# A change to a kernel

A Trainium2 kernel in Tile for eight cores. Each change is traced through the code before it is run; then its result is given, and at the end why.

## The inputs

From the reference program:

~~~python
kernel_name = 'mk_vit_tower_postln_d1_tok_img256_r4_887709'
~~~

The reference program's inputs, by name, type and shape, before any split over the cores:

~~~text
x: bfloat16 [4, 64, 128, 64]
L0_tok_W: bfloat16 [64, 1152]
L0_attn_Wq: bfloat16 [64, 64]
L0_attn_bq: bfloat16 [64]
L0_attn_Wk: bfloat16 [64, 64]
L0_attn_bk: bfloat16 [64]
L0_attn_Wv: bfloat16 [64, 64]
L0_attn_bv: bfloat16 [64]
L0_ffn_Wq_pk: bfloat16 [64, 512]
L0_ffn_pk_keys: bfloat16 [2, 64, 8, 32]
L0_ffn_Wq: bfloat16 [64, 512]
L0_ffn_keys_table: bfloat16 [32768, 64]
L0_ffn_values_table: bfloat16 [32768, 64]
L0_ffn_Wo: bfloat16 [512, 64]
~~~

## The kernel

This version passes the check below.

~~~python
import numpy as np
import ml_dtypes
import concourse.bass as bass
from concourse import mybir
DT = mybir.dt
A = mybir.AluOpType
AF = mybir.ActivationFunctionType
AX = mybir.AxisListType
F32, F16, BF = DT.float32, DT.float16, DT.bfloat16
NEG = -1e30
EPS_SEL = 2.0 ** -10
CUT = 40.0
ALL = ("core_a", "core_b", "hbm")
RG = [list(range(8))]
def input_shard_spec():
    return {
        "x": (("core_a", "core_b"), None, None, None),
        "L0_ffn_pk_keys": (None, None, ALL, None),
        "L0_ffn_Wq": (None, ALL),
        "L0_ffn_keys_table": (ALL, None),
        "L0_ffn_values_table": (ALL, None),
        "L0_ffn_Wo": (ALL, None),
    }
def _consts():
    k = np.arange(9)[:, None]
    p = np.arange(16)[None]
    ang = 2 * np.pi * k * p / 16
    dft = np.concatenate([np.cos(ang), -np.sin(ang)]) / 4.0
    dft[np.abs(dft) < 1e-12] = 0.0
    i = np.arange(128)
    ident = np.eye(128, dtype=np.float32)
    m_qk = np.where(i[None, :] <= i[:, None], 0.0, NEG)
    m_kq = np.where(i[:, None] <= i[None, :], 0.0, NEG)
    sq = np.concatenate([ident, m_qk, m_kq], axis=1).astype(ml_dtypes.bfloat16)
    off = np.stack([np.full(128, NEG), np.zeros(128)]).astype(np.float32)
    return dft.astype(np.float16), sq, off
def kernel(tc, ins, outs):
    nc = tc.nc
    V, S, G, PE = nc.vector, nc.scalar, nc.gpsimd, nc.tensor
    dft_np, sq_np, off_np = _consts()
    dft_d = nc.inline_tensor(dft_np, name="c_dft")
    sq_d = nc.inline_tensor(sq_np, name="c_sq")
    off_d = nc.inline_tensor(off_np, name="c_off")
    pid = nc.partition_id()
    half = pid % 2
    from contextlib import ExitStack
    with ExitStack() as st:
        cp = st.enter_context(tc.tile_pool(name="const", bufs=1))
        wp = st.enter_context(tc.tile_pool(name="work", bufs=2))
        psx = st.enter_context(tc.tile_pool(name="psx", bufs=3, space=bass.MemoryType.PSUM))
        psm = st.enter_context(tc.tile_pool(name="psm", bufs=3, space=bass.MemoryType.PSUM))
        psk = st.enter_context(tc.tile_pool(name="psk", bufs=2, space=bass.MemoryType.PSUM))
        pso = psm
        def ptile(name):
            return psm.tile([128, 512], F32, name=name, tag="m")
        xf = cp.tile([128, 72, 64], BF, name="xf")
        wtok = cp.tile([18, 64, 2, 64], BF, name="wtok")
        dft = cp.tile([18, 16], F16, name="dft")
        x = ins["x"]
        nc.sync.dma_start(out=wtok[:, :, 0, :], in_=ins["L0_tok_W"].rearrange("d (q c) -> q d c", c=64))
        nc.scalar.dma_start(out=dft[:], in_=dft_d[:, :])
        nc.sync.dma_start(out=xf[0:64, :, :], in_=x[0, :, 0:72, :])
        nc.sync.dma_start(out=xf[64:128, 0:64, :], in_=x[0, :, 64:128, :])
        sq = cp.tile([128, 384], BF, name="sq")
        nc.scalar.dma_start(out=sq[:], in_=sq_d[:, :])
        ident, m_qk, m_kq = sq[:, 0:128], sq[:, 128:256], sq[:, 256:384]
        wqa = cp.tile([128, 64], BF, name="wqa")
        wka = cp.tile([128, 64], BF, name="wka")
        wva = cp.tile([128, 65], BF, name="wva")
        for t in (wqa, wka, wva):
            V.memset(t[:], 0.0)
        V.memset(wva[64:65, 64:65], 1.0)
        for t, w, b in ((wqa, "Wq", "bq"), (wka, "Wk", "bk"), (wva, "Wv", "bv")):
            nc.scalar.dma_start(out=t[0:64, 0:64], in_=ins["L0_attn_" + w][:, :])
        for t, w, b in ((wqa, "Wq", "bq"), (wka, "Wk", "bk"), (wva, "Wv", "bv")):
            nc.sync.dma_start(out=t[64:65, 0:64], in_=ins["L0_attn_" + b][:].unsqueeze(0))
        kin = cp.tile([128, 64], BF, name="kin")
        V.memset(kin[:], 0.0)
        for p in range(2):
            nc.sync.dma_start(out=kin[64 * p:64 * p + 64, 32 * p:32 * p + 32],
                              in_=ins["L0_ffn_pk_keys"][p, :, 0, :])
        offv = cp.tile([128, 1], F32, name="offv")
        nc.sync.dma_start(out=offv[:], in_=off_d[bass.ds(half, 1), :].rearrange("a p -> p a"))
        wx = cp.tile([64, 128], BF, name="wx")
        for p in range(2):
            nc.sync.dma_start(out=wx[:, p * 32:p * 32 + 32],
                              in_=ins["L0_ffn_Wq_pk"][:, bass.ds(pid * 32 + p * 256, 32)])
        nc.sync.dma_start(out=wx[:, 64:128], in_=ins["L0_ffn_Wq"][:, :])
        wo = cp.tile([128, 64], BF, name="wo")
        V.memset(wo[64:128, :], 0.0)
        nc.sync.dma_start(out=wo[0:64, :], in_=ins["L0_ffn_Wo"][:, :])
        tab = cp.tile([128, 32, 128], BF, name="tab")
        nc.sync.dma_start(out=tab[:, :, 0:64], in_=ins["L0_ffn_values_table"].rearrange("(c p) d -> p c d", p=128))
        nc.sync.dma_start(out=tab[:, :, 64:128], in_=ins["L0_ffn_keys_table"].rearrange("(c p) d -> p c d", p=128))
        wz = cp.tile([128, 512], BF, name="wz")
        V.memset(wz[:], 0.0)
        ones = cp.tile([128, 128], BF, name="ones")
        V.memset(ones[:], 1.0)
        act0 = cp.tile([128, 1], F32, name="act0")
        S.activation(act0[:], wz[:, 0:1], AF.Exp)
        ps_w = ptile("ps_w")
        for i in range(16):
            PE.matmul(ps_w[:], wz[:, 0:128], wz[:], start=True, stop=True)
        h0s = cp.tile([128, 1024], F16, name="h0s")
        V.memset(h0s[64:128, :], 1.0)
        q1 = cp.tile([128, 512], F16, name="q1")
        V.memset(q1[64:128, :], 0.0)
        k1 = cp.tile([128, 1024], F16, name="k1")
        V.memset(k1[64:128, :], 1.0)
        neghalf = cp.tile([128, 4], F32, name="neghalf")
        G.memset(neghalf[:], -0.5)
        kaug = cp.tile([128, 64, 64], BF, name="kaug")
        kaf = kaug[:].rearrange("q a b -> q (a b)")
        G.memset(kaf[64:128, :], 1.0)
        qg = [cp.tile([128, 512], F16, name=f"qg{i}") for i in range(3)]
        for t in qg:
            G.memset(t[64:128, :], 0.0)
        vt = [cp.tile([128, 512], BF, name=f"vt{i}") for i in range(2)]
        for t in vt:
            G.memset(t[64:128, :], 0.0)
        qa = cp.tile([128, 4096], F16, name="qa")
        kx = cp.tile([128, 4096], F16, name="kx")
        vwa = cp.tile([128, 32, 65], F16, name="vwa")
        kbd = cp.tile([128, 128], BF, name="kbd")
        G.memset(kbd[:], 0.0)
        G.memset(vwa[:, :, 64:65], 1.0)
        G.memset(qa[0:64, :], 0.0)
        G.memset(kx[0:64, :], 1.0)
        ps_ma = psx.tile([128, 32, 16], F32, name="ps_ma", tag="x")
        ps_mb = psx.tile([128, 32, 16], F32, name="ps_mb", tag="x")
        for g in range(4):
            gs = slice(g * 16, g * 16 + 16)
            V.tensor_copy(wtok[:, gs, 1, :], wtok[:, gs, 0, :])
            for d in range(g * 16, g * 16 + 16):
                PE.matmul((ps_ma if d < 32 else ps_mb)[:, d % 32, :], wtok[:, d, :, :].rearrange("q u c -> q (u c)"), dft[:],
                          start=True, stop=True)
        m16 = cp.tile([128, 16, 64], F16, name="m16")
        S.copy(m16[:, :, 0:32], ps_ma[:].rearrange("q d p -> q p d"))
        V.tensor_copy(m16[:, :, 32:64], ps_mb[:].rearrange("q d p -> q p d"))
        V.tensor_copy(xf[64:128, 64:72, :], xf[64:128, 63:64, :].broadcast_to([64, 8, 64]))
        xv = xf[:].rearrange("q (n p) v -> q n p v", p=8)
        ps_l, ps_u = ptile("ps_l"), ptile("ps_u")
        for p in range(16):
            n0, pp = (0, p) if p < 8 else (1, p - 8)
            for u, ps in ((0, ps_l), (1, ps_u)):
                PE.matmul(ps[0:64, :], m16[64 * u:64 * u + 64, p, :],
                          xv[64 * u:64 * u + 64, n0:n0 + 8, pp, :].rearrange("q n v -> q v n"),
                          start=(p == 0), stop=(p == 15))
        h0v = h0s[0:64, :].rearrange("q (h v n) -> q h v n", h=2, n=16)
        for hf in range(2):
            vs = bass.ds(half * 32, 32) if hf == 0 else bass.ds(32 - half * 32, 32)
            for u, ps in ((0, ps_l), (1, ps_u)):
                src = ps[0:64, :].rearrange("q (v n) -> q v n", n=8)[:, vs, :]
                dst = h0v[:, hf, :, 8 * u:8 * u + 8]
                V.tensor_copy(dst, src)
        ps = ptile("ps_kt")
        PE.matmul(ps[0:64, 0:128], kin[:], ident, start=True, stop=True)
        S.copy(kbd[0:64, :], ps[0:64, 0:128])
        G.tensor_copy(kaug[0:32, :, :], kbd[0:32, 0:64].unsqueeze(1).broadcast_to([32, 64, 64]))
        G.tensor_copy(kaug[32:64, :, :], kbd[32:64, 64:128].unsqueeze(2).broadcast_to([32, 64, 64]))
        ps = ptile("ps_q")
        PE.matmul(ps[0:64, :], wqa[:], h0s[:, 0:512], start=True, stop=True)
        S.mul(q1[0:64, :], ps[0:64, :], 0.125)
        for i in range(2):
            ps = psx.tile([128, 512], F32, name="ps_k", tag="x")
            PE.matmul(ps[0:64, :], wka[:], h0s[:, i * 512:i * 512 + 512], start=True, stop=True)
            (S.copy if i else V.tensor_copy)(k1[0:64, i * 512:i * 512 + 512], ps[0:64, :])
        v1 = cp.tile([128, 8, 65], F16, name="v1")
        h0t = cp.tile([128, 4, 64], F32, name="h0t")
        def layernorm(z, out_of, n):
            st6 = wp.tile([128, 4, 6], F32, name="st6", tag="st6")
            mv = wp.tile([128, 4, 2], F32, name="mv", tag="mv")
            rstd = wp.tile([128, 4], F32, name="rstd", tag="rstd")
            for i in range(n):
                V.bn_stats(st6[:, i, :], z[:, i, :])
            for i in range(n):
                V.bn_aggr(mv[:, i, :], st6[:, i, :])
            V.tensor_scalar(rstd[:, 0:n], mv[:, 0:n, 1], 1e-5, None, A.add)
            G.tensor_tensor(out=rstd[:, 0:n], in0=rstd[:, 0:n], in1=neghalf[:, 0:n], op=A.pow)
            yield
            for i in range(n):
                V.tensor_scalar(out_of(i), z[:, i, :], mv[:, i, 0:1], rstd[:, i:i + 1], A.subtract, A.mult)
        hall = [cp.tile([64, 8, 256], F16, name=f"hall{i}") for i in range(2)]
        def attn1(hq):
            c0, tiles = 256 * hq, (2 * hq, 2 * hq + 1)
            mx = cp.tile([128, 2, 2], F32, name=f"mx1{hq}")
            for k, i in enumerate(tiles):
                w = (i + 1) * 128
                ps = psx.tile([128, 512], F32, name="ps_s", tag="x")
                PE.matmul(ps[:, w - 128:w], ident, m_qk, start=True, stop=True)
                PE.matmul(ps[:, 0:w], q1[:, i * 128:i * 128 + 128], k1[:, 0:w], start=False, stop=True, skip_group_check=True)
                V.tensor_reduce(mx[:, k, 0:1], ps[:, 0:w], axis=AX.X, op=A.max)
                ps = psx.tile([128, 512], F32, name="ps_s", tag="x")
                PE.matmul(ps[:], q1[:, i * 128:i * 128 + 128], k1[:, 512:1024], start=True, stop=True)
                V.tensor_reduce(mx[:, k, 1:2], ps[:], axis=AX.X, op=A.max)
            yield
            mxo = cp.tile([128, 2], F32, name=f"mxo1{hq}")
            V.scalar_tensor_tensor(out=mxo[:], in0=mx[:, :, 1], scalar=offv[:, 0:1], in1=mx[:, :, 0], op0=A.add, op1=A.max)
            nmx = cp.tile([128, 2], BF, name=f"nmx1{hq}")
            V.tensor_scalar(nmx[:], mxo[:], -1.0, None, A.mult)
            ps = ptile("ps_row")
            for k in range(2):
                PE.matmul(ps[64:65, k * 128:k * 128 + 128], nmx[:, k:k + 1], ident, start=True, stop=True)
            S.copy(q1[64:65, c0:c0 + 256], ps[64:65, 0:256])
            yield
            groups = [(4, 5), (6, 7), (0, 1), (2, 3)][:3 + hq]
            probs = []
            for grp in groups:
                ps = ptile("ps_st")
                pt = wp.tile([128, 512], F16, name="pt", tag="pt", bufs=6)
                off = 0
                for kb in grp:
                    lo = max(kb * 128 - c0, 0) if kb < 4 else 0
                    diag = kb in tiles
                    n = 256 - lo
                    if diag:
                        PE.matmul(ps[:, off:off + 128], ident, m_kq, start=True, stop=True)
                    PE.matmul(ps[:, off:off + n], k1[:, kb * 128:kb * 128 + 128], q1[:, c0 + lo:c0 + 256],
                              start=not diag, stop=True, skip_group_check=True)
                    probs.append((kb, lo, off, pt))
                    off += n
                S.activation(pt[:, 0:off], ps[:, 0:off], AF.Exp, bias=(offv[:, 0:1] if grp[0] >= 4 else 0.0))
            yield
            po = pso.tile([128, 2, 65], F32, name="po1", tag="m")
            first = True
            for kb, lo, o, pt in probs:
                for k in range(lo // 128, 2):
                    PE.matmul(po[:, k, :], pt[:, o + k * 128 - lo:o + k * 128 - lo + 128], v1[:, kb, :],
                              start=first, stop=True, skip_group_check=True)
                    first = False
            yield
            rs = cp.tile([128, 2], F32, name=f"rs1{hq}")
            V.reciprocal(rs[:], po[:, :, 64])
            z1 = cp.tile([128, 2, 64], F32, name=f"z1{hq}")
            for k in range(2):
                V.scalar_tensor_tensor(out=z1[:, k, :], in0=po[:, k, 0:64], scalar=rs[:, k:k + 1], in1=h0t[:, tiles[k], :],
                                       op0=A.mult, op1=A.add)
            h16 = cp.tile([128, 2, 64], F16, name=f"h16{hq}")
            for _ in layernorm(z1[:], lambda k: h16[:, k, :], 2):
                pass
            yield
            ht = cp.tile([64, 256], F16, name=f"ht{hq}")
            ps = ptile("ps_ht")
            for k in range(2):
                PE.matmul(ps[0:64, k * 128:k * 128 + 128], h16[:, k, :], ident, start=True, stop=True)
            V.tensor_copy(ht[:], ps[0:64, 0:256])
            with tc.collective(replica_groups=RG, shared_outs=[hall[hq][:]], sems=1) as cc:
                (recv,) = cc.sems
                cc.remote_dma_broadcast_einops(hall[hq][:], ht[:], remote_sem=recv, repeat="R p f -> S p R f")
                cc.wait_inc(recv, 16, acquire=[hall[hq][:]])
            yield
        def values1():
            for g in range(2):
                ps = ptile("ps_v")
                pv = ps[:, 0:260].rearrange("q (a b) -> q a b", b=65)
                for i in range(4):
                    t = g * 4 + i
                    PE.matmul(pv[:, i, :], h0s[:, t * 128:t * 128 + 128], wva[:], start=True, stop=True)
                S.copy(v1[:, g * 4:g * 4 + 4, :], pv)
            ps = ptile("ps_h0t")
            ph = ps[:, 0:256].rearrange("q (a b) -> q a b", b=64)
            for i in range(4):
                PE.matmul(ph[:, i, :], h0s[0:64, i * 128:i * 128 + 128], ident[0:64, 0:64], start=True, stop=True)
            S.copy(h0t[:], ph)
        ET = mybir.EngineType
        a0, a1 = attn1(0), attn1(1)
        pe_order = ExitStack()
        pe_order.enter_context(tc.manual_schedule(engines={ET.PE}))
        next(a0)
        values1()
        next(a0)
        next(a0)
        next(a0)
        next(a0)
        next(a1)
        next(a0)
        next(a1)
        next(a1)
        wx_s = cp.tile([64, 128], BF, name="wx_s")
        V.tensor_copy(wx_s[:, 0:64], wx[:, 0:64])
        V.tensor_scalar(wx_s[:, 64:128], wx[:, 64:128], 0.125, None, A.mult)
        part = cp.tile([128, 4, 512], F16, name="part")
        hres = cp.tile([64, 4, 128], F16, name="hres")
        zbs, rzs = {}, {}
        crow = nc.dram_tensor("crow", [8, 8, 128], F16)
        mrow = nc.dram_tensor("mrow", [16, 4, 128], F16)
        zrow = nc.dram_tensor("zrow", [8, 4, 128], F32)
        def front(r, i0=0, n=4):
            qr = qg[r % 3]
            if i0 == 0:
                rzs[r] = wp.tile([128, 4], F32, name="rz", tag="rz", bufs=4)
            ca, cb = i0 * 128, (i0 + n) * 128
            ps = ptile("ps_qp")
            for c in range(ca, cb, 256):
                PE.matmul(ps[:, c:c + 256], wx_s[:], hall[c // 256][:, r, :], start=True, stop=True)
            yield
            S.copy(qr[0:64, ca:cb], ps[0:64, ca:cb])
            S.copy(qa[64:128, r * 512 + ca:r * 512 + cb], ps[64:128, ca:cb])
            yield
            ps = ptile("ps_s2")
            for i in range(n):
                c0 = (i0 + i) * 128
                PE.matmul(ps[:, i * 128:i * 128 + 128], qr[:, c0:c0 + 128], kbd[:], start=True, stop=True)
            yield
            sv = ps[:].rearrange("q (a b) -> q a b", b=128)
            if r > 0:
                ss = wp.tile([128, 4, 128], F32, name="ss", tag="ss")
                S.copy(ss[:], sv)
                sv = ss[:]
                yield
            t16 = wp.tile([128, 4, 2, 16], F32, name="t16", tag="t16")
            for i in range(n):
                src = [sv[:, i, p * 64:p * 64 + 64] for p in range(2)]
                s2 = [wp.tile([128, 64], F32, name="s2", tag="s2", bufs=8) for _ in range(2)]
                for p in range(2):
                    V.max(t16[:, i, p, 0:8], src[p])
                for p in range(2):
                    V.match_replace(s2[p][:], in_to_replace=t16[:, i, p, 0:8], in_values=src[p], imm_value=-3e38)
                for p in range(2):
                    V.max(t16[:, i, p, 8:16], s2[p][:])
                yield
            cand = wp.tile([128, 4, 60], F32, name="cand", tag="cand")
            off = 0
            for a0, a1, nb in ((0, 1, 16), (1, 4, 8), (4, 8, 3), (8, 16, 1)):
                na = a1 - a0
                V.tensor_tensor(out=cand[:, 0:n, off:off + na * nb].rearrange("q i (a b) -> q i a b", b=nb),
                                in0=t16[:, 0:n, 1, 0:nb].unsqueeze(2).broadcast_to([128, n, na, nb]),
                                in1=t16[:, 0:n, 0, a0:a1].unsqueeze(3).broadcast_to([128, n, na, nb]), op=A.add)
                off += na * nb
            yield
            f16_ = wp.tile([128, 4, 16], F32, name="f16_", tag="f16_")
            for i in range(0, n, 2):
                c2 = [wp.tile([128, 60], F32, name="c2", tag="c2", bufs=4) for _ in range(2)]
                for k in range(2):
                    V.max(f16_[:, i + k, 0:8], cand[:, i + k, :])
                for k in range(2):
                    V.match_replace(c2[k][:], in_to_replace=f16_[:, i + k, 0:8], in_values=cand[:, i + k, :], imm_value=-3e38)
                for k in range(2):
                    V.max(f16_[:, i + k, 8:16], c2[k][:])
                yield
            cc_ = wp.tile([128, 4], F32, name="cc_", tag="cc_")
            chl = wp.tile([128, 2, 4], F16, name="chl", tag="chl")
            V.scalar_tensor_tensor(out=cc_[:, 0:n], in0=f16_[:, 0:n, 0], scalar=EPS_SEL - CUT, in1=f16_[:, 0:n, 15],
                                   op0=A.add, op1=A.max)
            V.tensor_scalar(cc_[:, 0:n], cc_[:, 0:n], -1.0, EPS_SEL, A.mult, A.add)
            V.tensor_copy(chl[:, 0, 0:n], cc_[:, 0:n])
            V.tensor_tensor(out=f16_[:, 0:n], in0=f16_[:, 0:n], in1=cc_[:, 0:n].unsqueeze(2).broadcast_to([128, n, 16]), op=A.add)
            V.tensor_tensor(out=chl[:, 1, 0:n], in0=cc_[:, 0:n], in1=chl[:, 0, 0:n], op=A.subtract)
            if r > 1:
                nc.sync.dma_start(out=crow[r].rearrange("a p -> p a"), in_=chl[:].rearrange("p h i -> p (h i)"))
                nc.sync.dma_start(out=qr[64:66, :], in_=crow[r].rearrange("(h i) p -> h (i p)", h=2))
            else:
                ps = ptile("ps_c")
                for i in range(n):
                    PE.matmul(ps[64:66, i * 128:i * 128 + 128], chl[:, :, i], ident, start=True, stop=True)
                yield
                S.copy(qr[64:66, i0 * 128:(i0 + n) * 128], ps[64:66, 0:n * 128])
            yield
            ez = wp.tile([128, 4, 16], BF, name="ez", tag="ez")
            S.activation(ez[:, 0:n], f16_[:, 0:n], AF.Exp)
            yield
            rz = rzs[r]
            V.tensor_reduce(rz[:, i0:i0 + n], ez[:, 0:n], axis=AX.X, op=A.add)
            V.reciprocal(rz[:, i0:i0 + n], rz[:, i0:i0 + n])
            nc.sync.dma_start(out=zrow[r, i0:i0 + n, :].rearrange("a p -> p a"), in_=rz[:, i0:i0 + n])
            if i0 + n == 4:
                zb = wp.tile([128, 512], F32, name="zb", tag="zb", bufs=3)
                nc.sync.dma_start(out=zb[:], in_=zrow[r].rearrange("a p -> (a p)").unsqueeze(0).broadcast_to([128, 512]))
                zbs[r] = zb
            yield
        def values(r):
            ps = ptile("ps_vw")
            pw = ps[:, 0:256].rearrange("q (a b) -> q a b", b=64)
            for i in range(4):
                PE.matmul(pw[:, i, :], vt[r % 2][:, i * 128:i * 128 + 128], wo[:], start=True, stop=True)
            yield
            V.tensor_tensor(out=vwa[:, r * 4:r * 4 + 4, 0:64], in0=pw,
                            in1=rzs.pop(r)[:].unsqueeze(2).broadcast_to([128, 4, 64]), op=A.mult)
            yield
        oas = {}
        def attn(r, kr):
            diag = kr == r
            k0, q0 = kr * 512, r * 512
            mx = wp.tile([128, 4], F32, name="mx", tag="mx")
            pend = []
            for i in range(4):
                q = qa[:, q0 + i * 128:q0 + i * 128 + 128]
                w = (i + 1) * 128 if diag else 512
                ps = ptile("ps_s")
                if diag:
                    PE.matmul(ps[:, w - 128:w], ident, m_qk, start=True, stop=True)
                PE.matmul(ps[:, 0:w], q, kx[:, k0:k0 + w], start=not diag, stop=True, skip_group_check=True)
                if pend:
                    V.tensor_reduce(*pend.pop(), axis=AX.X, op=A.max)
                pend.append((mx[:, i:i + 1], ps[:, 0:w]))
                yield
            V.tensor_reduce(*pend.pop(), axis=AX.X, op=A.max)
            nmx = wp.tile([128, 4], F16, name="nmx", tag="nmx")
            merge = diag and r % 2 == 1
            if merge:
                V.tensor_scalar(nmx[:], mx[:], -1.0, 0.0, A.mult, A.min)
            else:
                V.tensor_scalar(nmx[:], mx[:], -1.0, None, A.mult)
            yield
            p0 = 32 if diag else 0
            if r == 7 and diag:
                ps = ptile("ps_row")
                for i in range(4):
                    PE.matmul(ps[p0:p0 + 1, i * 128:i * 128 + 128], nmx[:, i:i + 1], ident, start=True, stop=True)
                yield
                S.copy(qa[p0:p0 + 1, q0:q0 + 512], ps[p0:p0 + 1, :])
            else:
                m = mrow[r + 8 * diag]
                nc.sync.dma_start(out=m.rearrange("a p -> p a"), in_=nmx[:])
                nc.sync.dma_start(out=qa[p0:p0 + 1, q0:q0 + 512], in_=m.rearrange("a p -> (a p)").unsqueeze(0))
                yield
            yield "gate"
            if merge:
                fa = wp.tile([128, 4], F32, name="fa", tag="fa")
                S.activation(fa[:], nmx[:], AF.Exp)
            po = pso.tile([128, 4, 65], F32, name="po", tag="m")
            def pv():
                kb, lo, pt = pend.pop(0)
                for i in range(lo // 128, 4):
                    PE.matmul(po[:, i, :], pt[:, i * 128:i * 128 + 128], vwa[:, kr * 4 + kb, :],
                              start=(kb == 0 and i == 0), stop=True, skip_group_check=True)
            for kb in range(4):
                lo = kb * 128 if diag else 0
                ps = ptile("ps_st")
                if diag:
                    PE.matmul(ps[:, lo:lo + 128], ident, m_kq, start=True, stop=True)
                PE.matmul(ps[:, lo:512], kx[:, k0 + kb * 128:k0 + kb * 128 + 128], qa[:, q0 + lo:q0 + 512],
                          start=not diag, stop=True, skip_group_check=True)
                if pend:
                    pv()
                pt = wp.tile([128, 512], F16, name="pt", tag="pt", bufs=6)
                S.activation(pt[:, lo:512], ps[:, lo:512], AF.Exp)
                pend.append((kb, lo, pt))
                yield "st"
            pv()
            if merge:
                oa = oas.pop(r)
                V.tensor_tensor(out=oa[:], in0=oa[:], in1=fa[:].unsqueeze(2).broadcast_to([128, 4, 65]), op=A.mult)
            yield "st"
            if not diag:
                oa = cp.tile([128, 4, 65], F32, name=f"oa{r}")
                V.tensor_copy(oa[:], po[:])
                oas[r] = oa
                yield
                return
            src = po
            if merge:
                src = wp.tile([128, 4, 65], F32, name="om", tag="om")
                V.tensor_tensor(out=src[:], in0=po[:], in1=oa[:], op=A.add)
            rs = wp.tile([128, 4], F32, name="rs", tag="rs")
            V.reciprocal(rs[:], src[:, :, 64])
            V.tensor_tensor(out=part[:, r // 2, (r % 2) * 256:(r % 2) * 256 + 256].rearrange("q (a b) -> q a b", b=64),
                            in0=src[:, :, 0:64], in1=rs[:].unsqueeze(2).broadcast_to([128, 4, 64]), op=A.mult)
            if r % 2:
                exchs.append(exchange(r // 2))
            yield
        def exchange(g):
            prc = wp.tile([128, 8, 64], F16, name="prc", tag="prc")
            with tc.collective(replica_groups=RG, shared_outs=[prc[:]], sems=1) as cc:
                (recv,) = cc.sems
                cc.remote_dma_broadcast_einops(prc[:], part[:, g, :].rearrange("p (s f) -> p s f", f=64),
                                               remote_sem=recv, rearrange="R p S f -> S p R f")
                cc.wait_inc(recv, 16, acquire=[prc[:]])
            for _ in range(5):
                yield
            ps = ptile("ps_y")
            PE.matmul(ps[:, 0:64], hres[:, g, :], ident[0:64, 0:64], start=True, stop=False)
            for h in range(8):
                PE.matmul(ps[:, 0:64], ident, prc[:, h, :], start=False, stop=(h == 7))
            yield
            y = wp.tile([128, 64], BF, name="y", tag="y")
            for _ in layernorm(ps[:, 0:64].unsqueeze(1), lambda i: y[:], 1):
                yield
                yield
                yield
            yall = wp.tile([128, 8, 64], BF, name="yall", tag="yall")
            with tc.collective(replica_groups=RG, shared_outs=[yall[:]], sems=1) as cc:
                (recv,) = cc.sems
                cc.remote_dma_broadcast_einops(yall[:], y[:], remote_sem=recv, repeat="R p f -> S p R f")
                cc.wait_inc(recv, 16, acquire=[yall[:]])
            nc.sync.dma_start(out=outs[0][g, :, :].rearrange("(t p) d -> p t d", p=128), in_=yall[:])
            yield
        units = [(0, h * 256, 256, list(range(4 * k, 4 * k + 4))) for h in range(2) for k in range(8)]
        units += [(r, 0, 512, [2 * k, 2 * k + 1]) for r in range(1, 8) for k in range(16)]
        NU = len(units)
        f0 = front(0, 0, 2)
        f1 = front(0, 2, 2)
        for _ in range(4):
            next(f0)
        next(a1)
        for _ in range(4):
            next(f0)
        next(a1)
        next(a1)
        for _ in f0:
            pass
        for _ in range(3):
            next(f1)
        pe_order.close()
        fronts, attns, exchs, ret = [], [], [], []
        kvs, left = {}, {r: 16 for r in range(8)}
        es, bs = {}, {}
        def is_pool(t):
            return (t % 2 == 0 or t % 32 == 7) and t < NU - 3
        def advance(queue):
            while queue:
                try:
                    return next(queue[0])
                except StopIteration:
                    queue.pop(0)
        ready = {}
        def advance_attn():
            advance(attns)
            for g in attns[1:2]:
                if ready.get(g) != "gate":
                    ready[g] = next(g, "gate")
        def xpart(t, h):
            r, lo, n, chunks = units[t]
            xs = psx.tile([128, 512], F32, name="xs", tag="x")
            cs = chunks[h * len(chunks) // 2:(h + 1) * len(chunks) // 2]
            for k, j in enumerate(cs):
                PE.matmul(xs[:, k * n:k * n + n], kaf[:, j * 128:j * 128 + 128], qg[r % 3][:, lo:lo + n],
                          start=True, stop=True)
            return xs
        def retrieve(t, w):
            r, lo, n, chunks = units[t]
            if r not in kvs:
                kvs[r] = psk.tile([128, 512], F32, name="kv", tag="kv")
            for k, j in enumerate(chunks):
                first, last = left[r] == 16 and k == 0, k == len(chunks) - 1 and left[r] == 1
                PE.matmul(kvs[r][:, lo:lo + n], tab[:, j, :], w[:, k * n:k * n + n], start=first, stop=last,
                          skip_group_check=True)
            left[r] -= 1
            if left[r] == 0:
                kv = kvs.pop(r)
                zb = zbs.pop(r)
                V.tensor_tensor(out=kx[64:128, r * 512:r * 512 + 512], in0=kv[64:128, :], in1=zb[64:128, :], op=A.mult)
                S.copy(vt[r % 2][0:64, :], kv[0:64, :])
                attns.append(values(r))
                if r < 7 and r % 2 == 0:
                    attns.append(attn(r + 1, r))
                attns.append(attn(r, r))
        with tc.manual_schedule(engines={ET.SP}):
            xn = [xpart(0, 0), xpart(0, 1)]
            for t in range(NU + 12):
                xc = xn
                if t < NU:
                    e = wp.tile([128, 1024], BF, name="e", tag="e", bufs=10)
                    es[t] = e
                if t + 1 < NU:
                    xn = [xpart(t + 1, 0)]
                if t < NU:
                    for h in range(2):
                        S.activation(e[:, h * 512:h * 512 + 512], xc[h][:], AF.Exp)
                if t + 1 < NU:
                    xn.append(xpart(t + 1, 1))
                for item in [i for i in ret if i[0] <= t]:
                    ret.remove(item)
                    retrieve(*item[1:])
                if t - 1 in es:
                    b = wp.tile([128, 1024], BF, name="b", tag="b", bufs=8)
                    V.tensor_scalar(b[:], es[t - 1][:], 1.0, None, A.is_ge)
                    bs[t - 1] = b
                for d in (1, 2):
                    if t - d in bs and is_pool(t - d) == (d == 1):
                        w = wp.tile([128, 1024], BF, name="w", tag="w", bufs=8)
                        (G if d == 1 else V).tensor_tensor(out=w[:], in0=bs.pop(t - d)[:], in1=es.pop(t - d)[:], op=A.mult)
                        u0 = (t - d) // 16 * 16
                        ret.append((max(t + (6 if d == 1 else 3), u0), t - d, w))
                if t == 40:
                    hcat = cp.tile([64, 2, 2048], F16, name="hcat")
                    for b in range(2):
                        V.tensor_copy(hcat[:, b, :], hall[b][:].rearrange("q r c -> q (r c)"))
                    tile_off = (pid // 4) * 256 + (pid % 4) // 2 * 2048 + (pid % 2) * 128
                    for g in range(4):
                        V.tensor_copy(hres[:, g, :], hcat[:].rearrange("q b c -> q (b c)")[:, bass.ds(tile_off + g * 512, 128)])
                if t == 0:
                    fronts.append(f1)
                    fronts.append(front(1))
                elif t % 16 == 10 and t // 16 + 2 < 8:
                    fronts.append(front(t // 16 + 2))
                advance(fronts)
                if t < 12:
                    advance(fronts)
                advance_attn()
                advance(exchs)
            while attns or exchs:
                advance(attns)
                advance(exchs)
~~~

## The check

Each version is built for the chip and then run in the instruction-level simulator with its race detector on. The run must end, and the outputs must be finite and agree with the reference within bounds. A version can fail by a data race, a semaphore race, a deadlock, NaN or inf, wrong values, a read of memory that it has not written, or a refusal by the build. The simulator fills memory that was never written with NaN and refuses most reads of bytes that still belong to an earlier tile. Tile gives a tile its slot at its first write; tiles of one tag take their slots in the order in which the code first writes them, while other ready work may be reordered; a deadlock over slots is found when the kernel is built.

## Change 1, to the kernel above

~~~diff
--- before.py
+++ after.py
@@ -499,8 +499,6 @@
         next(a1)
         for _ in f0:
             pass
-        for _ in range(3):
-            next(f1)
         pe_order.close()
         fronts, attns, exchs, ret = [], [], [], []
         kvs, left = {}, {r: 16 for r in range(8)}
@@ -545,10 +543,14 @@
                 if r < 7 and r % 2 == 0:
                     attns.append(attn(r + 1, r))
                 attns.append(attn(r, r))
-        with tc.manual_schedule(engines={ET.SP}):
+        with ExitStack() as sched:
+            sched.enter_context(tc.manual_schedule(engines={ET.SP, ET.PE}))
             xn = [xpart(0, 0), xpart(0, 1)]
             for t in range(NU + 12):
                 xc = xn
+                if t == 7:
+                    sched.close()
+                    sched.enter_context(tc.manual_schedule(engines={ET.SP}))
                 if t < NU:
                     e = wp.tile([128, 1024], BF, name="e", tag="e", bufs=10)
                     es[t] = e
@@ -579,13 +581,18 @@
                     tile_off = (pid // 4) * 256 + (pid % 4) // 2 * 2048 + (pid % 2) * 128
                     for g in range(4):
                         V.tensor_copy(hres[:, g, :], hcat[:].rearrange("q b c -> q (b c)")[:, bass.ds(tile_off + g * 512, 128)])
-                if t == 0:
+                if 2 <= t <= 6:
+                    fronts.append(f1)
+                    for _ in range((2, 2, 2, 1, 1)[t - 2]):
+                        advance(fronts)
+                    fronts.clear()
+                if t == 7:
                     fronts.append(f1)
                     fronts.append(front(1))
                 elif t % 16 == 10 and t // 16 + 2 < 8:
                     fronts.append(front(t // 16 + 2))
                 advance(fronts)
-                if t < 12:
+                if t < 15:
                     advance(fronts)
                 advance_attn()
                 advance(exchs)
~~~

### Trace

**Step 1. The hunks.**
- Hunk 1 removes three `next(f1)` calls that ran before `pe_order.close()`. It touches `ps_qp`, `ps_s2` (PSUM tag `m`), `qg[0]` rows 0:64 and `qa` rows 64:128, columns 256:512.
- Hunk 2 replaces the SP-only manual schedule by an `ExitStack` holding SP and PE, closed and reopened as SP-only at t == 7. It touches the order of `xpart` (tag `x`), `retrieve` (tag `kv`) and `front` matmuls.
- Hunk 3 steps `f1` by 2, 2, 2, 1, 1 at t = 2..6, clearing `fronts` each time. At t == 7 it queues `f1` and `front(1)`, and double advancing lasts while t < 15.

**Step 2. How many steps `f1` has.** `f1 = front(0, 2, 2)` has r = 0, i0 = 2, n = 2. Its yields are:
- 1 after `ps_qp`; 2 after the two `S.copy`; 3 after `ps_s2`.
- No `ss` yield, since `if r > 0` is false.
- 4 and 5 from `for i in range(n)`; 6 after `cand`.
- 7 from `range(0, n, 2)`, one trip.
- 8 after the `ps_c` matmuls; 9 after `S.copy(qr[64:66, i0 * 128:(i0 + n) * 128], ...)`; 10 after `ez`; 11 after the `zrow` and `zb` DMAs.

The code for `f0`, which takes four and then four more steps before `a1` finishes, agrees: step 8 is its last PE work.

**Step 3. Where those steps now fall.** t = 2 does 1 and 2, t = 3 does 3 and 4, t = 4 does 5 and 6, t = 5 does 7, t = 6 does 8. The ordinary `advance(fronts)` calls at t = 2..6 find an empty list, because of `fronts.clear()`. At t = 0 and 1 the list is also empty. At t = 7, `fronts.append(f1)` is followed by two advances, so steps 9 and 10 are there. At t = 8 comes step 11, then `front(1)` step 1.

**Step 4. Is hall[1] produced before `f1` reads it?** `a1` has six yields. The printed `next(a1)` calls number three, then one, then two, which is six. The last includes the broadcast into `hall[1]` and its `cc.wait_inc`. All precede t = 0, so `ps_qp` at t = 2 reads received data.

**Step 5. Can PE in written order starve on slots through t = 6?** PE order is `xpart(0,*)`, then two `xpart` per trip, `f1` matmuls at t = 2, 3, 6, and `retrieve` at t = 6. Tag `x` has three slots and each is freed by an `S.activation`, which needs only its own matmuls. At t = 6, `retrieve` takes unit 1: unit 1 is not pool, its `w` is made at t = 3 and is due at 3 + 3 = 6. Unit 0 is pool, made at t = 1, due at 7. The `w` inputs come from V and S work written earlier. Tag `m` tiles `ps_qp`, `ps_s2`, `ps_c` are each read by S or V before a fourth is wanted. No cycle appears.

**Step 6. Does closing and re-entering the stack drop anything?** `sched.close()` leaves the context, and `sched.enter_context(...)` on an emptied `ExitStack` is legal Python. Data dependences are tracked per tile regardless, so order on PE after t = 7 is still constrained by them.

**Step 7. Does the first half of r = 0 stay whole?** Units 0..7 are `(0, 0, 256, ...)` and read `qg[0][:, 0:256]`. `for _ in f0: pass` completed those columns, including rows 64:66. Those units are unaffected by the delay.

**Step 8. When are columns 256:512 first read?** Units 8..15 are `(0, 256, 256, ...)`. Trip t emits `xpart(t + 1, 0)` and `xpart(t + 1, 1)` before it reaches the front section. So t = 7 emits `xpart(8, 0)` and `xpart(8, 1)`, whose moving operand is `qg[r % 3][:, lo:lo + n]` = `qg[0][:, 256:512]`, all 128 partitions. Only afterwards in the same trip does `advance(fronts)` run step 9, the `S.copy` to `qg[0][64:66, 256:512]`.

The read is therefore written before the write. Dependence tracking makes that a WAR: the copy waits for the matmuls. It cannot become a read of the new value. There is no race.

**Step 9. What do those matmuls read in rows 64:66?** `G.memset(t[64:128, :], 0.0)` fills rows 64:128 of every `qg`. Rows 0:64 come from step 2 at t = 2. So nothing is unwritten: the shift rows hold zero. `kaf[64:128, :]` is 1.0, so the intended product is score + c_hi + c_lo, and unit 8 gets the bare score.

**Step 10. Consequence.** The shift is c = -max(s16, s1 + EPS_SEL - CUT) + EPS_SEL, meant to put the 16th best score at about zero. For unit 8, chunks 0..3 (512 of 4096 keys) and queries 256:512 of r = 0, `e = exp(s)` replaces exp(s + c). `A.is_ge` against 1.0 then keeps every key with s ≥ 0 rather than only the top 16. With scores of both signs that is a large share of 512 keys. The weights lack the factor exp(c), while `rz` and `zb` normalise with shifted sums.

Both `kx` (keys) and `vt`, then `vwa` (values), for these tokens are wrong on every core. All later attention over r = 0's block is affected. If scores were large, `kx` in F16 could overflow, but the printed code does not give the input scale.

**Step 11. The later fronts.** `xpart(9)` is emitted at t = 8, after step 9, so units 9..15 are right. `front(1)` has 15 yields: step 1 at t = 8, two per trip at t = 9..14 reaching 13, its shift copy, at t = 14. `xpart(16)` is emitted at t = 15, so it is in time. `front(2)` starts at t = 17 and reaches its `crow` DMA step, 12, at t = 28, ahead of t = 31. `zbs[0]` is set at t = 8, before unit 15's retrieve.

**Step 12. Weighing.** One certain fault stands: the `f1` shift arrives one step late for unit 8, on every schedule, reading legal zeros. The run is expected to build and end with finite but wrong outputs. Overflow to inf is a lesser possibility, dependent on score size; a weak contribution hidden by tolerance is a smaller one still.

Verdict before the run: it gives wrong values (chance of passing: 5 in 100).

### Result

The version produced NaN or inf.

~~~text
concourse.bass_interp.WorkerFailure: Worker process crashed during simulation: 1 (exit code 1), 2 (exit code 1), 3 (exit code 1), 4 (exit code 1), 5 (exit code 1), 6 (exit code 1), 7 (exit code 1), 8 (exit code 1)
Worker 1 raised bass_rust.NonfiniteError: kx_198 has 16286 nonfinite elements, 24.8504638671875%
(The other workers' errors are in this exception's `raised`, and on stderr.)
~~~

## Trying a fix

Steps 8 to 10 found it. In `kx_198`, 16286 at 24.85% implies 65536 elements, likely a 128 by 512 slice, nearly filling rows 64:128, columns 256:512 (16384): F16 overflow from unit 8's unshifted exponentials. The ninth `f1` step must precede t = 7's `xpart(8, 0)`.

~~~diff
--- before.py
+++ after.py
@@ -584,5 +584,5 @@
                 if 2 <= t <= 6:
                     fronts.append(f1)
-                    for _ in range((2, 2, 2, 1, 1)[t - 2]):
+                    for _ in range((2, 2, 2, 1, 2)[t - 2]):
                         advance(fronts)
                     fronts.clear()
~~~

Trip 6 now runs steps 8 and 9, so both halves of unit 8 read the shift rows after `S.copy` writes them. The TensorE order inside the manual schedule stays as built. Steps 10 and 11 fall at t = 7, and `front(1)` makes its shift copy at t = 14, before `xpart(16, 0)` at t = 15. Extra slots are not needed. A remaining risk is a later fault that the overflow hid, which the counts of the later fronts do not suggest. Chance of passing: 92 in 100.

The patched version passed the check.

The run confirms that the ninth `f1` step at t = 6 removes the nonfinite values; it does not show by which operation they arose, and the patched version was not run on a chip. The patch cures the fault and keeps all hunks, giving up only the one-step pace of trip 6. Running that step at the head of trip 7, before `xpart(t + 1, 0)`, would be another place. No run tested a hunk alone.

## Why change 1 failed

Tile orders conflicting accesses as the program writes them, so a read written before a write of the same bytes gets the old bytes.

Before the change, three early `next(f1)` calls and two advances per trip put the copy into `qg[0][64:66, 256:512]` at t = 2, five trips before unit 8's matmuls were written.

On a chip the same written order would feed zeros to unit 8, so the result would be wrong there too; not run.

The trace in hindsight. Steps 8 to 10 found the real cause, and the passing run bears them out. The wrong part is step 12, which ranked "finite but wrong outputs" first and called overflow "a lesser possibility".

Step 10 had already noted that "`kx` in F16 could overflow" and then left the size open. The input scale is indeed not printed, but `EPS_SEL - CUT` with `CUT = 40.0` clamps the shift where the best score leads the 16th by more than 40, so the code allows for large scores. The sums for `kx` are multiplied by `zb`, the reciprocal of the shifted sum, so each weight that unit 8 keeps is too large by exp(-c). There -c is about the larger of the 16th best score and the best score less 40. Once it is well past about 11, that factor alone exceeds what F16 holds, so NaN or inf deserved more weight. The code points that way without proving it.

The trace's counts hold for the failing version: eleven yields in `f1`, step 9 at t = 7, unit 1 retrieved at t = 6, the `front(1)` shift at t = 14, and the `crow` DMA of `front(2)` at t = 28. In the patched version `front(1)` still copies its shift at t = 14, and the `crow` DMA of `front(2)` moves to t = 27. The runs showed no second fault.

To carry over. When a change re-times a generator's steps inside a software-pipelined loop, count the steps done before the line that emits the next unit's reads. If the value missed is an exponent's shift and the result goes to F16, weigh overflow before finite wrong values.
